# A change to a kernel

A Trainium2 kernel in raw Bass. Each change is traced through the code before it is run; then its result is given, and at the end why.

## The inputs

The reference program's inputs, by name, type and shape:

~~~text
L0_attn_x: float32 [4, 1024, 256]
L0_attn_qkv_w: float32 [256, 768]
L0_attn_qkv_b: float32 [768]
L0_attn_gate_w: float32 [256, 256]
L0_attn_gate_b: float32 [256]
L0_attn_ln_g: float32 [256]
L0_attn_ln_b: float32 [256]
L0_ffn_w_q: float32 [256, 512]
L0_ffn_w_k: float32 [256, 512]
L0_ffn_w_gate: float32 [256, 64]
L0_ffn_value_experts: float32 [8, 8, 256, 64]
L0_ffn_output_experts: float32 [8, 8, 64, 256]
L1_attn_Wq: float32 [256, 256]
L1_attn_bq: float32 [256]
L1_attn_Wk: float32 [256, 256]
L1_attn_bk: float32 [256]
L1_attn_Wv: float32 [256, 256]
L1_attn_bv: float32 [256]
L1_attn_Wo: float32 [256, 256]
L1_attn_bo: float32 [256]
L1_attn_dp_w1: float32 [256, 128]
L1_attn_dp_b1: float32 [128]
L1_attn_ln_g: float32 [128]
L1_attn_ln_b: float32 [128]
L1_attn_dp_w2: float32 [128, 1]
L1_attn_dp_b2: float32 [1]
L1_attn_g_w1: float32 [1, 16]
L1_attn_g_b1: float32 [16]
L1_attn_g_w2: float32 [16, 1]
L1_attn_g_b2: float32 [1]
L1_ffn_w1_w: float32 [1024, 256]
L1_ffn_w1_s: float32 [1024]
L1_ffn_w2_w: float32 [1024, 256]
L1_ffn_w2_s: float32 [1024]
L1_ffn_h1_w: float32 [1024, 1024]
L1_ffn_h1_s: float32 [1024]
L1_ffn_h2_w: float32 [1024, 1024]
L1_ffn_h2_s: float32 [1024]
L1_ffn_w3_w: float32 [256, 1024]
L1_ffn_w3_s: float32 [256]
~~~

## The kernel

This version passes the check below. Parts that the changes do not touch are left out, as marked.

~~~python
from collections import namedtuple
from contextlib import ExitStack
import numpy as np
import concourse.bass as bass
from concourse import mybir
ALU = mybir.AluOpType
ACT = mybir.ActivationFunctionType
F32 = mybir.dt.float32
F32R = mybir.dt.float32r
BF16 = mybir.dt.bfloat16
AX_X = mybir.AxisListType.X
P = 128
D = 256
KC = D // P
SEQS = 4
T = 1024
NT = T // P
HALF = 512
NH = T // HALF
EPS = 1e-5
DEN_EPS = 1e-6
H0, DH0, NE = 8, 64, 8
SCALE0 = DH0 ** -0.5
# ... lines 24 to 29 left out
class Memory:
    def __init__(self, nc, ctx):
        def sb(name, shape, dt=F32):
            return ctx.enter_context(nc.sbuf_tensor("sb_" + name, shape, dt))
        self.ps = ctx.enter_context(nc.psum_tensor("sums", [P, 8 * HALF], F32))
        self.x = sb("x", [P, NT, D])
        self.nx = sb("nx", [P, NT, D])
        self.stats, self.moments = sb("stats", [P, NT, 6]), sb("moments", [P, NT, 2])
        self.sd, self.rstd, self.eps = sb("sd", [P, NT]), sb("rstd", [P, NT]), sb("eps", [P, 1])
        self.ident, self.ident16 = sb("ident", [P, P]), sb("ident16", [P, P], BF16)
        self.mask_kq, self.mask_qk = sb("mask_kq", [P, P], BF16), sb("mask_qk", [P, P], BF16)
        self.weights_copy, self.weights_copied, self.weights_given = None, None, []
        self.misfit = sb("misfit", [P, 1])
# ... lines 43 to 53 left out
def signals(nc, ctx, stage, names):
    return namedtuple(stage, names)(*(ctx.enter_context(nc.semaphore(f"{stage}_{n}")) for n in names.split()))
# ... lines 56 to 58 left out
FETCH = " nx_in nx_stats nx_moments nx_sd nx_chain nx_ready"
ENTRY = " transposed xT_ready x_copied"
def inverse_sd(step, dve, m, r, var, sd):
    step(dve.reciprocal(r, sd))
    step(dve.tensor_tensor(sd, r, r, ALU.mult))
    step(dve.scalar_tensor_tensor(sd, var, m.eps[:, 0:1], sd, ALU.add, ALU.mult))
    step(dve.tensor_scalar(sd, sd, -0.5, 1.5, ALU.mult, ALU.add))
    step(dve.tensor_tensor(r, r, sd, ALU.mult))
def fetch_load(sp, m, s, src):
    sp.dma_start(m.nx[:, :, :], src).then_inc(s.nx_in, 16)
def fetch_stats(dve, m, s):
    dve.wait_ge(s.nx_in, 16)
    for t in range(NT):
        last = dve.bn_stats(m.stats[:, t, :], m.nx[:, t, :])
# ... lines 73 to 77 left out
def fetch_sd(act, m, s):
    act.wait_ge(s.nx_moments, 1)
    act.activation(m.sd[:, :], m.moments[:, :, 1], ACT.Sqrt, bias=m.eps[:, 0:1]).then_inc(s.nx_sd, 1)
def fetch_rstd(dve, m, s):
    dve.wait_ge(s.nx_sd, 1)
    inverse_sd(Chain(dve, s.nx_chain), dve, m, m.rstd[:, :], m.moments[:, :, 1], m.sd[:, :])
def fetch_scale(dve, m, s, t):
    dve.tensor_scalar(m.nx[:, t, :], m.nx[:, t, :], m.moments[:, t, 0:1], m.rstd[:, t:t + 1],
                      ALU.subtract, ALU.mult).then_inc(s.nx_ready, 1)
def fetch_norm(dve, m, s):
# ... lines 88 to 107 stand in the diff
            clear(pool, s)
        @block.sync
        def _(sp):
            copy_weights(sp, m)
def copy_weights(sp, m):
    at = 0
    for given in m.weights_given:
        _p, c, n = given.shape
        sp.dma_start(m.weights_copy[:, at:at + c * n], given.rearrange("p c n -> p (c n)")).then_inc(m.weights_copied, 16)
# ... lines 117 to 119 left out
def entry_transpose(pe, m, s):
    for t in range(NT):
        if t >= ENTRY_BANKS:
            pe.wait_ge(s.xT_ready, t - ENTRY_BANKS + 1)
        for c in range(KC):
            last = pe.transpose(bank(m.ps, t % ENTRY_BANKS, c * P, (c + 1) * P), m.nx[:, t, c * P:(c + 1) * P], m.ident[:, :])
        last.then_inc(s.transposed, 1)
def entry_copy(act, m, s, xT, affine=None):
    for t in range(NT):
# ... lines 129 to 133 left out
        else:
            last = act.copy(xT[:, :, t * P:(t + 1) * P],
                            bank(m.ps, t % ENTRY_BANKS, 0, D).rearrange("p (c q) -> p c q", c=KC))
        last.then_inc(s.xT_ready, 1)
def entry_residual(pool, m, s):
    pool.tensor_copy(m.x[:, :, :], m.nx[:, :, :]).then_inc(s.x_copied, 1)
# ... lines 140 to 146 left out
def layer1(nc, ctx, m, I, src, dst):
    sb = lambda name, shape, dt=F32: ctx.enter_context(nc.sbuf_tensor("l1_" + name, shape, dt))
    wqkv, wgate = sb("wqkv", [P, KC, 3 * D]), sb("wgate", [P, KC, D])
    bqkv, bgate, hbgate = sb("bqkv", [P, 6]), sb("bgate", [P, KC]), sb("hbgate", [P, KC])
    bv, lng, lnb = sb("bv", [P, D]), sb("lng", [P, KC]), sb("lnb", [P, KC])
    qT, kT = sb("qT", [P, KC, T]), sb("kT", [P, KC, T])
    v = sb("v", [P, NT, D + 2])
    gate = sb("gate", [P, 2 * NH, HALF])
    kg = sb("kg", [P, 2 * NH, HALF])
# ... lines 156 to 176 stand in the diff
            s = s1
            @block.gpsimd
            def _(pool):
                clear(pool, s2)
                for j in range(2 * NG):
                    n, c = divmod(j // 2, KC)
                    pool.wait_ge(s.exp_ready, j + 1)
                    out = (kT if j % 2 == 0 else qT)[:, c, n * HALF:(n + 1) * HALF]
                    pool.wait_ge(s.relu_ready, j + 1)
                    pool.tensor_tensor(out, out, neg[:, j, :], ALU.add).then_inc(s.qkT_ready, 1)
            @block.sync
            def _(sp):
                sp.dma_start(m.x[:, :, :], src[b]).then_inc(s.x_in, 16)
                sp.wait_ge(s.x_in, 16)
# ... lines 191 to 216 left out
            def _(act):
                entry_copy(act, m, s, xT, affine=(lng, lnb))
                for g in range(NG):
                    c = g % KC
                    act.wait_ge(s.gate_mm, g + 1)
                    act.activation(gate[:, g, :], bank(m.ps, 2 + g % 2), ACT.Tanh, scale=0.5,
                                   bias=hbgate[:, c:c + 1]).then_inc(s.gate_read, 1)
                    for j in (2 * g, 2 * g + 1):
                        act.wait_ge(s.min_ready, j + 1)
                        act.activation(neg[:, j, :], neg[:, j, :], ACT.Exp).then_inc(s.exp_ready, 1)
            @block.vector
            def _(dve):
                for g in range(NG):
# ... lines 230 to 232 left out
                    dve.tensor_scalar(gate[:, g, :], gate[:, g, :], 0.5, 0.5, ALU.mult, ALU.add).then_inc(s.half_gate, 1)
                    dve.wait_ge(s.half_gate, g + 1)
                    dve.wait_ge(s.qk_mm, 2 * g + 1)
                    dve.scalar_tensor_tensor(kg[:, g, :], bank(m.ps, 4 + g % 2), bqkv[:, 2 + c:3 + c], gate[:, g, :],
                                             ALU.add, ALU.mult).then_inc(s.k_gated, 1)
# ... lines 238 to 247 left out
        with nc.Block() as block:
            s = s2
            @block.gpsimd
            def _(pool):
                clear(pool, s1)
                for k in range(NT):
                    pool.wait_ge(s.score_copied, k + 1)
                    diag = AT[:, k, k * P:(k + 1) * P]
                    pool.affine_select(out=diag, in_=diag, compare_op=ALU.is_ge, fill=0.0, base=0, pattern=[[1, P]],
                                       channel_multiplier=-1).then_inc(s.masked, 1)
# ... lines 258 to 278 left out
            def _(act):
                for k in range(NT):
                    if k == 4:
                        fetch_sd(act, m, s)
                    act.wait_ge(s.score_mm, k + 1)
                    act.copy(AT[:, k, k * P:T], bank(m.ps, 2 * (k % 2), k * P, T)).then_inc(s.score_copied, 1)
            @block.vector
            def _(dve):
                fetch_stats(dve, m, s)
                for t in range(NT):
                    if t == 4:
                        fetch_norm(dve, m, s)
                    dve.wait_ge(s.out_mm, t + 1)
                    dve.tensor_scalar(den[:, t, 0:1], bank(m.ps, 4 + t % 2, D, D + 1), DEN_EPS, None, ALU.add).then_inc(s.den, 1)
                    dve.wait_ge(s.den, t + 1)
                    dve.reciprocal(den[:, t, 1:2], den[:, t, 0:1]).then_inc(s.rden, 1)
                    dve.wait_ge(s.rden, t + 1)
                    dve.scalar_tensor_tensor(y[:, t, :], bank(m.ps, 4 + t % 2, 0, D), den[:, t, 1:2], m.x[:, t, :],
                                             ALU.mult, ALU.add).then_inc(s.y_ready, 1)
            @block.sync
            def _(sp):
                fetch_load(sp, m, s, src[(b + 1) % SEQS])
                store(sp, s, y, dst[b])
    return ld, s0, s1, s2
# ... lines 303 to 309 left out
def layer2(nc, ctx, m, I, src, dst):
    sb = lambda name, shape, dt=F32: ctx.enter_context(nc.sbuf_tensor("l2_" + name, shape, dt))
    wq, wk, wg = sb("wq", [P, KC, H0 * DH0]), sb("wk", [P, KC, H0 * DH0]), sb("wg", [P, KC, H0 * NE])
    prio = sb("prio", [P, NE])
    pick = sb("pick", [P, H0 * NE])
    xT = sb("xT", [P, KC, T])
    vx = sb("vx", [P, NT, H0, P])
    oT = sb("oT", [P, H0 // 2, T])
    N = NT * H0 * NE
# ... lines 319 to 321 left out
    top, win = sb("top", [P, NT * H0]), sb("win", [P, NT * H0])
    sel = sb("sel", [P, H0 // 2 * NE, P], F32R)
    ve, oe = sb("ve", [P, 2, KC, HALF]), sb("oe", [P, NE, D])
    half = lambda odd: slice(DH0 * odd, DH0 * odd + DH0)
    vcol = lambda h: half(h % 2)
    dens = lambda h: half(1 - h % 2)
    by_head = lambda x: x[:, :].rearrange("p (n e) -> p n e", e=NE)
    every = lambda x: x[:, :].unsqueeze(2).to_broadcast([P, NT * H0, NE])
    ld = signals(nc, ctx, "l2_load", "weights ones sel")
    s0 = signals(nc, ctx, "l2_first", FETCH)
    s1 = signals(nc, ctx, "l2_values", VALUES2)
    s2 = signals(nc, ctx, "l2_attn", ATTN2)
    s3 = signals(nc, ctx, "l2_out", OUT2)
    s4 = signals(nc, ctx, "l2_entry", ENTRY2)
    sf = signals(nc, ctx, "l2_next", FETCH)
    def load(sp):
        pairs = [(wq, "wq2"), (wk, "wk2"), (wg, "wg2"), (prio, "prio"), (pick, "pick")]
        for tile, name in pairs:
            sp.dma_start(tile[:], I[name]).then_inc(ld.weights, 16)
# ... lines 341 to 352 stand in the diff
            pe.wait_ge(s4.xT_ready, t)
        for c in range(KC):
            last = pe.transpose(bank(m.ps, ENTRY, c * P, (c + 1) * P), m.nx[:, t, c * P:(c + 1) * P], m.ident[:, :])
        last.then_inc(s4.transposed, 1)
    def entry_take(act, t):
        act.wait_ge(s4.transposed, t + 1)
        act.copy(xT[:, :, t * P:(t + 1) * P], bank(m.ps, ENTRY, 0, D).rearrange("p (c q) -> p c q", c=KC)).then_inc(s4.xT_ready, 1)
    def gate_logits(pe):
        pe.wait_ge(s4.xT_ready, NT)
        for t in range(NT):
            for c in range(KC):
                last = pe.matmul(bank(m.ps, ENTRY, t * 64, t * 64 + 64), xT[:, c, t * P:(t + 1) * P], wg[:, c, :],
                                 start=(c == 0), stop=(c == KC - 1))
        last.then_inc(s4.logits, 1)
    def gate_exp(act):
        act.wait_ge(s4.exp_in, 1)
        act.activation(z[:, :], z[:, :], ACT.Exp).then_inc(s4.exp_out, 1)
    def gate_steps(dve):
        step = Chain(dve, s4.chain)
        def clamped():
            dve.wait_ge(s4.logits, 1)
            dve.tensor_scalar(z[:, :], bank(m.ps, ENTRY), -1.0, CLAMP, ALU.mult, ALU.min).then_inc(s4.exp_in, 1)
        def raised():
            dve.wait_ge(s4.exp_out, 1)
            step(dve.tensor_scalar(z[:, :], z[:, :], 1.0, None, ALU.add))
        return [clamped, lambda: None, raised,
                lambda: step(dve.reciprocal(g[:, :], z[:, :])),
                lambda: step(dve.tensor_reduce(top[:, :], by_head(g), AX_X, ALU.max)),
                lambda: step(dve.tensor_tensor(by_head(first), by_head(g), every(top), ALU.is_equal)),
                lambda: step(dve.tensor_tensor(by_head(first), by_head(first),
                                               prio[:, :].unsqueeze(1).to_broadcast([P, NT * H0, NE]), ALU.mult)),
# ... lines 384 to 404 stand in the diff
    def gates_and_values(own):
        sb = lambda name, shape, dt=F32: own.enter_context(nc.sbuf_tensor("l2a_" + name, shape, dt))
        xhi, xlo = sb("xhi", [P, KC, T], F32R), sb("xlo", [P, KC, T], F32R)
        vhi, vlo = sb("vhi", [P, 2, KC, HALF], F32R), sb("vlo", [P, 2, KC, HALF], F32R)
        VM = 6
        vm = sb("vm", [P, VM, HALF])
        RING = 7
        by_key = lambda x: x.rearrange("p (k e) -> p k e", e=NE)
        order = [(h, t) for h in range(H0) for t in range(NT)]
# ... lines 414 to 417 left out
        with nc.Block() as block:
            @block.sync
            def _(sp):
                for h in range(2, H0):
                    sp.wait_ge(s.ve_lo, h - 1)
                    sp.dma_start(ve[:, h % 2, :, :], I["ve2"][:, :, h]).then_inc((s.even_ve_in, s.odd_ve_in)[h % 2], 16)
            @block.tensor
            def _(pe):
                for n, (h, t) in enumerate(order):
                    if h == 0:
                        pe.wait_ge(s.x_parts, t + 1)
                    if t == 0:
                        pe.wait_ge(s.ve_lo, h + 1)
                    if n >= RING:
                        pe.wait_ge(s.value_masked, n - RING + 1)
                    for c in range(KC):
                        for x, v in ((xhi, vhi), (xhi, vlo), (xlo, vhi)):
                            last = pe.matmul(bank(m.ps, n % RING), x[:, c, t * P:(t + 1) * P], v[:, h % 2, c, :],
                                             start=(c == 0 and x is xhi and v is vhi), stop=(c == KC - 1 and x is xlo))
                    last.then_inc(s.value_mm, 1)
                warm(pe, 7, 8)
            @block.scalar
            def _(act):
                def expert_hi(h):
                    if h >= 2:
                        act.wait_ge((s.even_ve_in, s.odd_ve_in)[h % 2], 16 * (h // 2))
                        act.wait_ge(s.value_mm, NT * (h - 1))
                    act.copy(vhi[:, h % 2, :, :], ve[:, h % 2, :, :]).then_inc(s.ve_hi, 1)
                expert_hi(0)
                for t in range(NT):
                    cols = slice(t * P, (t + 1) * P)
                    act.copy(xhi[:, :, cols], xT[:, :, cols]).then_inc(s.x_hi, 1)
                for h in range(1, H0):
                    expert_hi(h)
            @block.vector
            def _(dve):
                for t in range(NT):
                    cols = slice(t * P, (t + 1) * P)
                    dve.wait_ge(s.x_hi, t + 1)
                    dve.tensor_tensor(xlo[:, :, cols], xT[:, :, cols], xhi[:, :, cols].bitcast(F32), ALU.subtract).then_inc(s.x_parts, 1)
                for n, (h, t) in enumerate(order):
                    dve.wait_ge(s.value_mm, n + 1)
                    if n >= VM:
                        k = n - VM
                        dve.wait_ge(s.pool_v_ready if pooled(k) else s.v_ready, pools_to(k) if pooled(k) else dves_to(k))
                    at = (t * H0 + h) * NE
                    dve.tensor_tensor(by_key(vm[:, n % VM, :]), by_key(bank(m.ps, n % RING)),
                                      gm[:, at:at + NE].unsqueeze(1).to_broadcast([P, DH0, NE]), ALU.mult).then_inc(s.value_masked, 1)
                    if not pooled(n):
                        dve.wait_ge(s.value_masked, n + 1)
                        dve.tensor_reduce(vx[:, t, h, vcol(h)], by_key(vm[:, n % VM, :]), AX_X, ALU.add).then_inc(s.v_ready, 1)
            @block.gpsimd
            def _(pool):
# ... lines 471 to 480 left out
                for n, (h, t) in enumerate(order):
                    if t == 1 and 1 <= h < H0 - 1:
                        expert_lo(h + 1)
                    if pooled(n):
# ... lines 485 to 488 left out
                        pool.tensor_tensor(vx[:, t, h, vcol(h)], slot[:, :, 0], slot[:, :, 1], ALU.add).then_inc(s.pool_v_ready, 1)
    def attention(own, b):
        sb = lambda name, shape, dt=F32: own.enter_context(nc.sbuf_tensor("l2b_" + name, shape, dt))
# ... lines 492 to 494 left out
        ROWS = DH0 + 1
        prob = sb("prob", [P, 2, T])
        mx = sb("mx", [P, H0, NT], F32R)
# ... lines 498 to 507 left out
        ticks = NT * (H0 + 2) + WAIT + 1
# ... lines 509 to 526 left out
        with nc.Block() as block:
            @block.sync
            def _(sp):
                fetch_load(sp, m, sf, src[(b + 1) % SEQS])
                sp.dma_start(oe[:, :, :], I["oe2"][:, 0]).then_inc(s.oe_in, 16)
                for h in range(H0):
                    if h >= 2:
                        sp.wait_ge(carried[h % 2], carried_to(h - 2))
                    if h >= RK:
                        sp.wait_ge(s.score_mm, U * (h - RK + 1))
                    for k in range(NT):
                        t = NT - 1 - k
                        sp.wait_ge(s.max_read, NT * h + k + 1)
                        sp.dma_start(qrow[DH0:ROWS, h % RK, t * P:(t + 1) * P].bitcast(F32),
                                     mx[:, h, t:t + 1].bitcast(F32)).then_inc(carried[h % 2], 16)
                sp.wait_ge(s.oe_in, 16)
# ... lines 543 to 621 left out
            def _(act):
# ... lines 623 to 646 left out
                def head_out(h):
# ... lines 648 to 650 left out
                    act.copy(oT[vcol(h), h // 2, :], bank(m.ps, PV, 0, T, vcol(h))).then_inc(s.o_read, 1)
                for x in range(ticks):
# ... lines 653 to 659 left out
                    if x == 3:
                        for n in range(NH):
                            act.wait_ge(s.gates_turned, n + 1)
                            act.copy(gmT[:, n * HALF:(n + 1) * HALF], bank(m.ps, 3 + n)).then_inc(s.gmT_ready, 1)
# ... lines 664 to 703 left out
            def _(pool):
                clear(pool, s1)
                clear(pool, s4)
                pool.memset(krow[DH0:ROWS, :, :].bitcast(F32), -1.0).then_inc(s.row_ready, 1)
                for h in range(H0):
                    pool.wait_ge(s.o_read, h + 1)
                    pool.wait_ge(s.den_read, h + 1)
                    part = oT[vcol(h), h // 2, :]
                    pool.tensor_tensor(part, part, rden[vcol(h), h % 2, :], ALU.mult).then_inc(s.o_ready, 1)
    def output_experts(own, b):
        sb = lambda name, shape, dt=F32: own.enter_context(nc.sbuf_tensor("l2c_" + name, shape, dt))
        ohi, olo = sb("ohi", [P, 2, NE, D], F32R), sb("olo", [P, 2, NE, D], F32R)
        RT, AHEAD = 4, 3
# ... lines 717 to 733 left out
        with nc.Block() as block:
            @block.sync
            def _(sp):
# ... lines 737 to 741 left out
                for h in range(2):
                    sp.dma_start(ve[:, h, :, :], I["ve2"][:, :, h]).then_inc(s.ve_in, 16)
# ... lines 744 to 746 left out
                for c in range(1, H0 // 2):
                    sp.wait_ge(s.oe_lo, 2 * c)
                    sp.dma_start(oe[:, :, :], I["oe2"][:, c]).then_inc(oe_in[c], 16)
# ... lines 750 to 757 left out
            def _(pool):
                clear(pool, s2)
                for i in range(len(blocks)):
                    pool.wait_ge(s.routed_hi, i + 1)
                    if i >= RT:
                        pool.wait_ge(s.out_mm, i - RT + 1)
                    pool.tensor_tensor(rlo[:, i % RT, :], routed[:, i % RT, :], rhi[:, i % RT, :].bitcast(F32),
                                       ALU.subtract).then_inc(s.routed_lo, 1)
            @block.scalar
            def _(act):
                def expert_hi(c, j):
# ... lines 769 to 773 left out
                    act.copy(ohi[:, c % 2, es, :], oe[:, es, :]).then_inc(s.oe_hi, 1)
                expert_hi(0, 0)
                expert_hi(0, 1)
                for i in range(len(blocks)):
# ... lines 778 to 784 left out
                    act.copy(rhi[:, i % RT, :], routed[:, i % RT, :]).then_inc(s.routed_hi, 1)
# ... lines 786 to 789 left out
                    if i == EXP_AT:
                        gate_exp(act)
                    if i in check_at:
# ... lines 793 to 796 left out
                        act.copy(rounded[:, j % 2, :], word[:, j % 2, :]).then_inc(s.weight_rounded, 1)
            @block.vector
            def _(dve):
                gates = gate_steps(dve)
# ... lines 801 to 807 left out
                for i, (c, e, n) in enumerate(blocks):
# ... lines 809 to 815 left out
                    dve.tensor_tensor(routed[:, i % RT, :], oT[:, c, n * HALF:(n + 1) * HALF], bank(m.ps, 4 + i % MASKS),
                                      ALU.mult).then_inc(s.routed, 1)
# ... lines 818 to 838 left out
                dve.tensor_tensor(m.misfit[:, :], m.misfit[:, :], worst[:, CHECKS:], ALU.max).then_inc(s.worst, 1)
# ... lines 840 to 843 left out
            def _(pe):
                for i in range(len(blocks) + AHEAD):
                    if i < len(blocks):
# ... lines 847 to 849 left out
                        pe.matmul(bank(m.ps, 4 + i % MASKS), sel[:, c * NE + e, :], gmT[:, n * HALF:(n + 1) * HALF],
                                  start=True, stop=True).then_inc(s.mask_mm, 1)
                    if i >= AHEAD:
# ... lines 853 to 856 left out
                        for j in range(HALF // P):
                            t, cols = n * (HALF // P) + j, slice(j * P, (j + 1) * P)
                            for r, w in ((rhi, ohi), (rhi, olo), (rlo, ohi)):
                                last = pe.matmul(m.ps[:, t * D:(t + 1) * D], r[:, k % RT, cols], w[:, c % 2, e, :],
                                                 start=(c == e == 0 and t % 2 == 0 and r is rhi and w is ohi),
                                                 stop=(c == H0 // 2 - 1 and e == NE - 1 and r is rlo), skip_group_check=True)
                        last.then_inc(s.out_mm, 1)
                    if i in turn_at:
                        pe.wait_ge(sf.nx_ready, turn_at[i] + 1)
                        entry_turn(pe, turn_at[i])
                    if i == LOGITS_AT:
                        gate_logits(pe)
# ... lines 869 to 875 left out
    return ld, s0, s1, s2, s3, s4, sf
# ... lines 877 to 880 left out
def layer3(nc, ctx, m, I, src, dst):
    sb = lambda name, shape, dt=F32: ctx.enter_context(nc.sbuf_tensor("l3_" + name, shape, dt))
# ... lines 883 to 885 left out
    QC = H1 // HPC
    HF = 128
    GF = 16
    wq, wk, wv, wo = sb("wq", [P, KC, D]), sb("wk", [P, KC, D]), sb("wv", [P, KC, D]), sb("wo", [P, KC, D])
    bq, bk, bv, bo = sb("bq", [P, KC]), sb("bk", [P, KC]), sb("bv", [P, D]), sb("bo", [P, D])
    w1 = sb("w1", [P, KC, HF])
    hv = sb("hv", [P, 4, HF])
# ... lines 893 to 899 stand in the diff
    qst, kst = sb("qst", [P, QC, T], F32R), sb("kst", [P, QC, T], F32R)
    vx = sb("vx", [P, NT, H1, 2 * DH1])
    ld = signals(nc, ctx, "l3_load", "weights ones select")
    s0 = signals(nc, ctx, "l3_first", FETCH)
    s1 = signals(nc, ctx, "l3_proj", PROJ3)
    s2 = signals(nc, ctx, "l3_attn", ATTN3)
    s3 = signals(nc, ctx, "l3_out", OUT3)
    sf = signals(nc, ctx, "l3_next", FETCH)
    with ExitStack() as own:
        given = own.enter_context(nc.sbuf_tensor("l3_select_given", [P, 2 * 2 * 4 * P], F32))
        given_pick = own.enter_context(nc.sbuf_tensor("l3_pick_given", [P, 2, P], F32))
        given_mask = own.enter_context(nc.sbuf_tensor("l3_mask_given", [P, 2, 2, P], F32))
        def load(sp):
            pairs = [(wq, "wq3"), (wk, "wk3"), (wv, "wv3"), (wo, "wo3"), (bq, "bq3"), (bk, "bk3"), (bv, "bv3"), (bo, "bo3"),
                     (w1, "w13"), (hv, "hv3"), (gv, "gv3"), (b2, "b23"), (krow, "krow3"), (given_pick, "rowpick3"),
                     (given_mask, "rowmask3")]
            for tile, name in pairs:
# ... lines 917 to 932 stand in the diff
        RZ = 4
        z, zhi, zlo = sb("z", [P, RZ, HALF]), sb("zhi", [P, RZ, HALF], F32R), sb("zlo", [P, RZ, HALF], F32R)
        v = sb("v", [P, NT, D])
        h = sb("h", [P, NT, HF])
        g = sb("g", [P, NT, GF])
        st, mom, sd, r = sb("st", [P, NT, 6]), sb("mom", [P, NT, 2]), sb("sd", [P, NT]), sb("r", [P, NT])
        drift, gate = sb("drift", [P, NT]), sb("gate", [P, NT])
        items = [(c, n, kind) for c in range(KC) for n in range(NH) for kind in (0, 1)]
        VECTOR_FROM = 3
        by_vector = lambda j: j % 2 == 1 and j // 2 >= VECTOR_FROM
        vectors_to = lambda j: sum(by_vector(jj) for jj in range(j + 1))
# ... lines 944 to 952 left out
        with nc.Block() as block:
            @block.tensor
            def _(pe):
# ... lines 956 to 972 left out
                for i, (c, n, kind) in enumerate(items):
# ... lines 974 to 976 left out
                    for j in (2 * i, 2 * i + 1):
                        if j >= 2:
                            k = j - 2
                            pe.wait_ge(s.dve_stacked if by_vector(k) else s.act_stacked,
                                       vectors_to(k) if by_vector(k) else scalars_to(k))
                        for a in range(2):
                            r = 2 * (j % 2) + a
                            pe.matmul(bank(m.ps, r), select[:, kind, 0, r, :], zhi[:, i % RZ, :], start=True, stop=False)
                            last = pe.matmul(bank(m.ps, r), select[:, kind, 1, r, :], zlo[:, i % RZ, :], start=False, stop=True)
# ... lines 986 to 995 left out
                for _ in range(WARM):
                    pe.matmul(bank(m.ps, PROJ), select[:, 0, 0, 0, :], select[:, 0, 0, :, :], start=True, stop=True)
            @block.scalar
            def _(act):
                entry_copy(act, m, s, xT)
                act.wait_ge(s.var_ready, NT)
                act.activation(sd[:, :], mom[:, :, 1], ACT.Sqrt, bias=m.eps[:, 0:1]).then_inc(s.sd_ready, 1)
# ... lines 1003 to 1013 left out
                for i in range(len(items)):
                    if i + 2 < len(items):
                        split(i + 2)
                    for j in (2 * i, 2 * i + 1):
                        if not by_vector(j):
# ... lines 1019 to 1022 left out
                            else:
                                act.copy(to, got).then_inc(s.act_stacked, 1)
# ... lines 1025 to 1034 left out
            def _(pool):
                clear(pool, s3)
                clear(pool, sf)
                entry_residual(pool, m, s)
                for i in range(len(items)):
                    pool.wait_ge(s.z_ready, i + 1)
                    pool.tensor_tensor(zlo[:, i % RZ, :], z[:, i % RZ, :], zhi[:, i % RZ, :].bitcast(F32),
                                       ALU.subtract).then_inc(s.lo_ready, 1)
            @block.vector
            def _(dve):
# ... lines 1045 to 1058 left out
                def gated(t):
                    dve.wait_ge(s.v_read, t + 1)
                    dve.tensor_scalar(vx[:, t, :, 0:DH1], v[:, t, :].rearrange("p (h k) -> p h k", h=H1), gate[:, t:t + 1],
                                      None, ALU.mult).then_inc(s.vx_ready, 1)
# ... lines 1063 to 1096 left out
    def attention(own, oraw, b):
        sb = lambda name, shape, dt=F32: own.enter_context(nc.sbuf_tensor("l3b_" + name, shape, dt))
# ... lines 1099 to 1139 left out
        with nc.Block() as block:
            @block.sync
            def _(sp):
                for u, (p, n) in enumerate(subs):
                    if u >= 2:
                        sp.wait_ge(shifted[u % 2], carried(u - 2))
                    for j in range(TPH):
                        if n:
                            sp.wait_ge(s.combined, combined_to(u, j))
                        else:
                            sp.wait_ge(s.max_read, last_tile(u) - TPH + j + 2)
                        at = n * HALF + j * P
                        for a in range(2):
                            sp.dma_start(qst[R * a + R // 2:R * a + R // 2 + 1, p, at:at + P].bitcast(F32),
                                         peak[:, u % RP, a, j:j + 1].bitcast(F32)).then_inc(shifted[u % 2], 16)
                fetch_load(sp, m, sf, src[(b + 1) % SEQS])
# ... lines 1156 to 1230 left out
            def _(act):
                def out(c):
                    g, n = chunks[c]
                    act.wait_ge(s.pv_mm, steps.index((c, keys[n][-1])) + 1)
                    act.copy(oraw[:, g, n * HALF:(n + 1) * HALF], bank(m.ps, PV)).then_inc(s.o_read, 1)
# ... lines 1236 to 1249 left out
            def _(dve):
                for i, (u, t, lo, hi) in enumerate(tiles):
                    p, n = subs[u]
                    out = (peak[:, u % RP] if n == 0 else (low if lo == 0 else high)[:, u % 2])[:, :, t % TPH]
                    if n == 0 and u >= RP:
                        dve.wait_ge(shifted[u % 2], carried(u - RP))
                    dve.wait_ge(s.max_mm, i + 1)
                    dve.reduce_max(out, max_pair(i)[:, :, 0:hi - lo], AX_X).then_inc(s.max_read, 1)
                    joined = slice(0, TPH - 1) if t % TPH == TPH - 2 else slice(TPH - 1, TPH)
                    if n and hi == (t + 1) * P and t % TPH >= TPH - 2:
                        dve.wait_ge(s.max_read, i + 1)
                        if u >= RP:
                            dve.wait_ge(shifted[u % 2], carried(u - RP))
                        dve.tensor_tensor(peak[:, u % RP, :, joined], low[:, u % 2, :, joined], high[:, u % 2, :, joined],
                                          ALU.max).then_inc(s.combined, 1)
                fetch_stats(dve, m, sf)
            @block.gpsimd
            def _(pool):
                clear(pool, s1)
    def output(own, oraw, b):
        sb = lambda name, shape, dt=F32: own.enter_context(nc.sbuf_tensor("l3c_" + name, shape, dt))
# ... lines 1271 to 1275 left out
        with nc.Block() as block:
# ... lines 1277 to 1304 left out
            def _(act):
                fetch_sd(act, m, sf)
                for t in range(NT):
                    act.wait_ge(s.turned_back, t + 1)
                    if t >= 2:
                        act.wait_ge(s.out_mm, t - 1)
                    act.copy(oT[:, t % 2, :, :], bank(m.ps, 2 + t % 2, 0, D).rearrange("p (c q) -> p c q", c=KC)).then_inc(s.oT_ready, 1)
            @block.vector
            def _(dve):
                dve.tensor_tensor(m.x[:, :, :], m.x[:, :, :], bo[:, :].unsqueeze(1).to_broadcast([P, NT, D]), ALU.add).then_inc(s.bias_added, 1)
                for step in range(NT + 2):
                    if step < NT:
# ... lines 1317 to 1323 left out
                        dve.tensor_tensor(o[:, t % 2, :].rearrange("p (h k) -> p h k", h=H1), heads[:, :, 0:DH1],
                                          rden[:, t % 2, :].unsqueeze(2).to_broadcast([P, H1, DH1]), ALU.mult).then_inc(s.o_ready, 1)
# ... lines 1326 to 1335 left out
            def _(pool):
                clear(pool, s2)
            @block.sync
            def _(sp):
                store(sp, s, y, dst[b])
# ... lines 1341 to 1355 left out
def layer4(nc, ctx, m, I, src, dst):
    sb = lambda name, shape, dt=F32: ctx.enter_context(nc.sbuf_tensor("l4_" + name, shape, dt))
    weights = [sb(name, [P, c, n], F32R) for name, c, n in WEIGHTS4]
# ... lines 1359 to 1362 left out
    ones = sb("ones", [P, 1])
    xhi, xlo = sb("xhi", [P, 2, KC, HALF], F32R), sb("xlo", [P, 2, KC, HALF], F32R)
    uhi, ulo = sb("uhi", [P, 2, HC, HALF], F32R), sb("ulo", [P, 2, HC, HALF], F32R)
    RT, RB, OUTS = 3, 6, HALF // P
    UNITS = SEQS * NH
    OUT = 6
    sil, made = sb("sil", [P, 2, HALF]), sb("made", [P, RT, HALF])
# ... lines 1370 to 1372 left out
    ld = signals(nc, ctx, "l4_load", LOAD4)
# ... lines 1374 to 1388 left out
    with nc.Block() as block:
        @block.tensor
        def _(pe):
            pe.wait_ge(ld.ones, 1)
            pe.matmul(bank(m.ps, 0, 0, 1, slice(0, 1)), m.misfit[:, :], ones[:, :], start=True,
                      stop=True).then_inc(ld.total, 1)
            def entry(n, j):
# ... lines 1396 to 1400 left out
                pe.wait_ge(s.nx_ready, t + 1)
# ... lines 1402 to 1408 left out
            misfit = pe.value_load(flag[0:1, 0:1])
# ... lines 1410 to 1462 left out
        def _(act):
            def next_sd(n):
                act.wait_ge(s.nx_moments, n + 1)
                act.activation(m.sd[:, half_tiles(n)], m.moments[:, half_tiles(n), 1], ACT.Sqrt,
                               bias=m.eps[:, 0:1]).then_inc(s.nx_sd, 1)
# ... lines 1468 to 1471 left out
            def hi_part(n, stage, o, ready, count):
                act.wait_ge(ready, count)
                k = chunk(n, stage, o)
                act.copy(uhi[:, slot(n, stage), o, :], made[:, k % RT, :]).then_inc(s.hi_ready, 1)
# ... lines 1476 to 1479 left out
            for n in range(UNITS):
# ... lines 1481 to 1490 left out
                if n:
                    act.wait_ge(s.y_moments, n)
                    act.activation(ysd[:, (n - 1) % 2, :], ymom[:, (n - 1) % 2, :, 1], ACT.Sqrt,
                                   bias=m.eps[:, 0:1]).then_inc(s.y_sd, 1)
# ... lines 1495 to 1507 left out
            act.activation(ysd[:, (UNITS - 1) % 2, :], ymom[:, (UNITS - 1) % 2, :, 1], ACT.Sqrt,
                           bias=m.eps[:, 0:1]).then_inc(s.y_sd, 1)
        @block.vector
        def _(dve):
# ... lines 1512 to 1522 left out
            def next_norm(n):
                dve.wait_ge(s.nx_sd, n + 1)
                inverse_sd(x_step, dve, m, m.rstd[:, half_tiles(n)], m.moments[:, half_tiles(n), 1], m.sd[:, half_tiles(n)])
                for t in range(OUTS * (n % 2), OUTS * (n % 2) + OUTS):
                    dve.tensor_scalar(m.nx[:, t, :], m.nx[:, t, :], m.moments[:, t, 0:1], m.rstd[:, t:t + 1],
                                      ALU.subtract, ALU.mult).then_inc(s.nx_ready, 1)
# ... lines 1529 to 1534 left out
            def split(n, stage, o):
                k = chunk(n, stage, o)
                dve.wait_ge(s.hi_ready, k + 1)
                dve.tensor_tensor(ulo[:, slot(n, stage), o, :], made[:, k % RT, :], uhi[:, slot(n, stage), o, :].bitcast(F32),
                                  ALU.subtract).then_inc(s.h_ready, 1)
            def outputs(n):
                dve.wait_ge(s.x_copied, n + 1)
                for j in range(OUTS):
                    t, there = n * OUTS + j, OUTS * (n % 2) + j
                    dve.wait_ge(s.out_mm, t + 1)
                    dve.tensor_tensor(out[:, j % 2, :], bank(m.ps, OUT + t % 2, 0, D), s3v[:, :], ALU.mult).then_inc(s.scaled, 1)
# ... lines 1546 to 1553 left out
            def normed(n):
                dve.wait_ge(s.y_sd, n + 1)
                inverse_sd(y_step, dve, m, yr[:, n % 2, :], ymom[:, n % 2, :, 1], ysd[:, n % 2, :])
                for j in range(OUTS):
                    there = OUTS * (n % 2) + j
                    dve.tensor_scalar(m.x[:, there, :], m.x[:, there, :], ymom[:, n % 2, j, 0:1], yr[:, n % 2, j:j + 1],
                                      ALU.subtract, ALU.mult).then_inc(s.y_ready, 1)
            dve.memset(ones[:, :], 1.0).then_inc(ld.ones, 1)
# ... lines 1562 to 1568 left out
            for n in range(UNITS):
                for o in range(HC):
# ... lines 1571 to 1575 left out
                    dve.scalar_tensor_tensor(made[:, k % RT, :], bank(m.ps, i % RB), scale[:, 1, o:o + 1],
                                             sil[:, (HC * n + o) % 2, :], ALU.mult, ALU.mult).then_inc(s.mul_ready, 1)
# ... lines 1578 to 1591 left out
        def _(pool):
            def residual(n):
                pool.wait_ge(s.nx_ready, OUTS * (n + 1))
                if n >= 2:
                    pool.wait_ge(y_out[n % 2], 16 * 2 * (n // 2))
                pool.tensor_copy(m.x[:, half_tiles(n), :], m.nx[:, half_tiles(n), :]).then_inc(s.x_copied, 1)
            residual(0)
            for n in range(UNITS):
                for o in range(HC):
                    k = chunk(n, 0, o)
                    pool.wait_ge(s.hi_ready, k + 1)
                    pool.tensor_tensor(ulo[:, slot(n, 0), o, :], made[:, k % RT, :], uhi[:, slot(n, 0), o, :].bitcast(F32),
                                       ALU.subtract).then_inc(s.h0_ready, 1)
                if n + 1 < UNITS:
                    residual(n + 1)
        @block.sync
        def _(sp):
            def load(n):
# ... lines 1610 to 1612 left out
                sp.dma_start(m.nx[:, half_tiles(n), :], src[n // NH][:, half_tiles(n), :]).then_inc(nx_in[n % 2], 16)
# ... lines 1614 to 1618 left out
            load(0)
            sp.wait_ge(m.weights_copied, 16 * len(WEIGHTS4))
            column = 0
            for weight, come, (_name, c, width) in zip(weights, arrived, WEIGHTS4):
# ... lines 1623 to 1625 left out
                if come is ld.w2_in:
                    sp.dma_start(scale[:], I["scale4"]).then_inc(ld.scales_in, 16)
                    sp.dma_start(s3v[:], I["s34"]).then_inc(ld.scales_in, 16)
                    load(1)
            load(2)
            for n in range(UNITS):
                if n + 3 < UNITS:
                    load(n + 3)
                store(n)
            for parity in range(2):
                sp.wait_ge(y_out[parity], 16 * UNITS // 2 * 2)
    return ld, s
def program(nc, I, layers, src, scratch):
# ... lines 1639 to 1660 stand in the diff
        rows = lambda dram: dram.rearrange("(b t p) d -> b p t d", b=SEQS, p=P)
        here = src
        for layer, there in zip(layers, scratch):
            with ExitStack() as own:
                used = layer(nc, own, m, I, rows(here), rows(there))
                with nc.Block() as block:
                    @block.gpsimd
                    def _(pool):
                        for stage in used:
                            clear(pool, stage)
# ... lines 1671 to 1677 left out
def constants():
    k, q = np.meshgrid(np.arange(P), np.arange(P), indexing="ij")
    hidden = np.float32(-2.0 ** 100)
    return {
        "ident": np.eye(P, dtype=np.float32), "mask_kq": np.where(q < k, hidden, np.float32(0.0)),
        "mask_qk": np.where(k < q, hidden, np.float32(0.0)),
    }
def layout1(i):
    return {
        "wqkv": lay(i["L0_attn_qkv_w"]), "wgate": lay(i["L0_attn_gate_w"]), "bqkv": by_partition(i["L0_attn_qkv_b"]),
        "bgate": by_partition(i["L0_attn_gate_b"]), "bv": to_all(i["L0_attn_qkv_b"][2 * D:]),
        "lng": by_partition(i["L0_attn_ln_g"]), "lnb": by_partition(i["L0_attn_ln_b"]),
    }
def layout2(i):
    pick = np.zeros((P, H0 // 2, NE, 2), np.float32)
    for c in range(H0 // 2):
        for e in range(NE):
            for a in range(2):
                pick[(2 * c + a) * NE + e::H0 * NE, c, e, a] = 1.0
    ve = i["L0_ffn_value_experts"].transpose(2, 1, 3, 0)
    oe = i["L0_ffn_output_experts"].reshape(NE, H0 // 2, P, D).transpose(2, 1, 0, 3)
    return {
        "wq2": lay(i["L0_ffn_w_q"]), "wk2": lay(i["L0_ffn_w_k"]), "wg2": lay(i["L0_ffn_w_gate"]),
        "ve2": lay(ve.reshape(D, -1)).reshape(P, KC, H0, NE * DH0), "oe2": oe,
        "prio": to_all(np.arange(NE, 0, -1, dtype=np.float32)),
        "pick": pick.reshape(P, -1),
    }
def layout3(i):
    out = np.arange(P)
    copy = out % (4 * DH1) // DH1
    select = np.zeros((P, 2, 2, 4, P), np.float32)
    for r in range(4):
        source = (2 * r + out // (4 * DH1)) * DH1 + out % DH1
        for kind, lo in ((0, copy == 1), (1, copy == 3)):
            used = copy != 2
            select[source[used], kind, lo[used].astype(int), r, out[used]] = 1.0
    krow = np.where(out % (4 * DH1) == 2 * DH1, np.float32(-1.0), np.float32(0.0)).reshape(P, 1)
    row = np.arange(P) % HPART
    rowpick, rowmask = np.zeros((P, 2, P), np.float32), np.zeros((P, 2, 2, P), np.float32)
    for part in range(2):
        rowpick[np.arange(P), part, row + HPART * part] = 1.0
        rowmask[:, 0, part, :] = constants()["mask_qk"][row + HPART * part, :]
        rowmask[:, 1, part, :] = constants()["mask_kq"][row + HPART * part, :]
    return {
# ... lines 1722 to 1727 left out
        "select3": select.reshape(P, -1), "krow3": krow, "rowpick3": rowpick, "rowmask3": rowmask,
# ... lines 1729 to 1736 left out
def kernel(**inputs):
    import concourse.bacc as bacc
    from concourse.bass_utils import run_bass_kernel_spmd
    given = {name: np.asarray(a) for name, a in inputs.items()}
    arrays = {"tokens": given["L0_attn_x"].reshape(SEQS * T, D), **constants(), **layout1(given), **layout2(given),
              **layout3(given), **layout4(given)}
    arrays = {name: np.ascontiguousarray(a) for name, a in arrays.items()}
    nc = bacc.Bacc("TRN2", target_bir_lowering=False, num_devices=1)
    I = {name: nc.dram_tensor(name, a.shape, mybir.dt.from_np(a.dtype), kind="ExternalInput").ap() for name, a in arrays.items()}
    scratch = [nc.dram_tensor(f"sums{n}", (SEQS * T, D), F32, kind="Internal").ap() for n in range(1, 4)]
    out = nc.dram_tensor("normed", (SEQS * T, D), F32, kind="ExternalOutput").ap()
    program(nc, I, [layer1, layer2, layer3, layer4], I["tokens"], [*scratch, out])
    got = run_bass_kernel_spmd(nc, [arrays], core_ids=[0]).results[0]["normed"]
    return got.reshape(SEQS, T, D)
~~~

## The check

Each version is built for the chip and then run in the instruction-level simulator with its race detector on. The run must end, and the outputs must be finite and agree with the reference within bounds. A version can fail by a data race, a semaphore race, a deadlock, NaN or inf, wrong values, a read of memory that it has not written, or a refusal by the build. The simulator fills memory that was never written with NaN and refuses most reads of bytes that still belong to an earlier tile.

## Change 1, to the kernel above

~~~diff
--- before.py
+++ after.py
@@ -88,20 +88,33 @@
     fetch_rstd(dve, m, s)
     for t in range(NT):
         fetch_scale(dve, m, s, t)
-def fetch_first(nc, m, s, src, load, prepare):
+def fetch_first(nc, m, s, src, load, begin=None, by_tensor=None, by_vector=None, by_scalar=None, by_pool=None):
     with nc.Block() as block:
         @block.sync
         def _(sp):
             fetch_load(sp, m, s, src)
             load(sp)
+        @block.tensor
+        def _(pe):
+            if by_tensor:
+                by_tensor(pe)
         @block.vector
         def _(dve):
+            if begin:
+                begin(dve)
             fetch_stats(dve, m, s)
             fetch_norm(dve, m, s)
-            prepare(dve)
+            if by_vector:
+                by_vector(dve)
         @block.scalar
         def _(act):
             fetch_sd(act, m, s)
+            if by_scalar:
+                by_scalar(act)
+        @block.gpsimd
+        def _(pool):
+            if by_pool:
+                by_pool(pool)
     with nc.Block() as block:
         @block.gpsimd
         def _(pool):
@@ -156,21 +169,31 @@
     neg = sb("neg", [P, 4 * NH, HALF])
     AT = sb("AT", [P, NT, T])
     den = sb("den", [P, NT, 2])
-    ld = signals(nc, ctx, "l1_load", "weights ones hb")
+    ld = signals(nc, ctx, "l1_load", "consts made weights ones hb")
     s0 = signals(nc, ctx, "l1_first", FETCH)
     xT, y = sb("xT", [P, KC, T]), sb("y", [P, NT, D])
     s1 = signals(nc, ctx, "l1_proj", PROJ1)
     s2 = signals(nc, ctx, "l1_attn", ATTN1)
     def load(sp):
+        for tile, name in ((m.ident[:, :], "ident"), (m.x[:, 0, 0:P], "mask_kq"), (m.x[:, 1, 0:P], "mask_qk")):
+            sp.dma_start(tile, I[name]).then_inc(ld.consts, 16)
         pairs = [(wqkv, "wqkv"), (wgate, "wgate"), (bqkv, "bqkv"), (bgate, "bgate"), (bv, "bv"), (lng, "lng"), (lnb, "lnb")]
         for tile, name in pairs:
             sp.dma_start(tile[:], I[name]).then_inc(ld.weights, 16)
         sp.wait_ge(ld.weights, 16 * len(pairs))
-    def prepare(dve):
-        dve.memset(v[:, :, D:D + 2], 1.0).then_inc(ld.ones, 1)
-        dve.wait_ge(ld.weights, 16 * 7)
-        dve.tensor_scalar(hbgate[:, :], bgate[:, :], 0.5, None, ALU.mult).then_inc(ld.hb, 1)
-    fetch_first(nc, m, s0, src[0], load, prepare)
+    def begin(dve):
+        dve.memset(m.eps[:, :], EPS).then_inc(ld.made, 1)
+        dve.memset(m.misfit[:, :], 0.0).then_inc(ld.made, 1)
+        dve.wait_ge(ld.made, 2)
+    def by_pool(pool):
+        pool.memset(v[:, :, D:D + 2], 1.0).then_inc(ld.ones, 1)
+        pool.wait_ge(ld.consts, 48)
+        pool.tensor_copy(m.ident16[:, :], m.ident[:, :]).then_inc(ld.made, 1)
+        pool.tensor_copy(m.mask_kq[:, :], m.x[:, 0, 0:P]).then_inc(ld.made, 1)
+        pool.tensor_copy(m.mask_qk[:, :], m.x[:, 1, 0:P]).then_inc(ld.made, 1)
+        pool.wait_ge(ld.weights, 16 * 7)
+        pool.tensor_scalar(hbgate[:, :], bgate[:, :], 0.5, None, ALU.mult).then_inc(ld.hb, 1)
+    fetch_first(nc, m, s0, src[0], load, begin=begin, by_pool=by_pool)
     NG = KC * NH
     with nc.Fori(0, SEQS) as b:
         with nc.Block() as block:
@@ -341,12 +364,6 @@
         for h in range(2):
             sp.dma_start(ve[:, h, :, :], I["ve2"][:, :, h]).then_inc(ld.weights, 16)
         sp.wait_ge(ld.weights, 16 * (len(pairs) + 2))
-    def prepare(dve):
-        dve.memset(vx[:, :, :, :], 1.0).then_inc(ld.ones, 1)
-        dve.wait_ge(ld.weights, 16 * 7)
-        dve.tensor_copy(sel[:, :, :].rearrange("p n (a k) -> p (n a) k", a=2),
-                        pick[:, :].unsqueeze(2).to_broadcast([P, H0 * NE, DH0])).then_inc(ld.sel, 1)
-    fetch_first(nc, m, s0, src[0], load, prepare)
     ENTRY = 7
     def entry_turn(pe, t):
         if t:
@@ -384,21 +401,25 @@
                 lambda: step(dve.tensor_reduce(win[:, :], by_head(first), AX_X, ALU.max)),
                 lambda: step(dve.tensor_tensor(by_head(first), by_head(first), every(win), ALU.is_equal)),
                 lambda: dve.tensor_tensor(gm[:, :], first[:, :], g[:, :], ALU.mult).then_inc(s4.gm_ready, 1)]
-    with nc.Block() as block:
-        @block.tensor
-        def _(pe):
-            for t in range(NT):
-                entry_turn(pe, t)
-            gate_logits(pe)
-        @block.scalar
-        def _(act):
-            for t in range(NT):
-                entry_take(act, t)
-            gate_exp(act)
-        @block.vector
-        def _(dve):
-            for gate_step in gate_steps(dve):
-                gate_step()
+    def by_tensor(pe):
+        for t in range(NT):
+            pe.wait_ge(s0.nx_ready, t + 1)
+            entry_turn(pe, t)
+        pe.wait_ge(ld.weights, 16 * 7)
+        gate_logits(pe)
+    def by_vector(dve):
+        for gate_step in gate_steps(dve):
+            gate_step()
+    def by_scalar(act):
+        for t in range(NT):
+            entry_take(act, t)
+        gate_exp(act)
+    def by_pool(pool):
+        pool.memset(vx[:, :, :, :], 1.0).then_inc(ld.ones, 1)
+        pool.wait_ge(ld.weights, 16 * 7)
+        pool.tensor_copy(sel[:, :, :].rearrange("p n (a k) -> p (n a) k", a=2),
+                         pick[:, :].unsqueeze(2).to_broadcast([P, H0 * NE, DH0])).then_inc(ld.sel, 1)
+    fetch_first(nc, m, s0, src[0], load, by_tensor=by_tensor, by_vector=by_vector, by_scalar=by_scalar, by_pool=by_pool)
     def warm(pe, at, times):
         for _ in range(times):
             pe.matmul(bank(m.ps, at), sel[:, 0, :], sel[:, 0:HALF // P, :], start=True, stop=True)
@@ -893,7 +914,6 @@
     gv = sb("gv", [P, 3, GF])
     b2 = sb("b2", [P, 2])
     select = sb("select", [P, 2, 2, 4, P], F32R)
-    identr = sb("identr", [P, P], F32R)
     krow = sb("krow", [P, 1])
     rowpick = sb("rowpick", [P, 2, P], BF16)
     rowmask_qk, rowmask_kq = sb("rowmask_qk", [P, 2, P], BF16), sb("rowmask_kq", [P, 2, P], BF16)
@@ -917,16 +937,15 @@
                 sp.dma_start(tile[:], I[name]).then_inc(ld.weights, 16)
             sp.dma_start(given[:, :], I["select3"]).then_inc(ld.weights, 16)
             sp.wait_ge(ld.weights, 16 * (len(pairs) + 1))
-        def prepare(dve):
-            dve.memset(vx[:, :, :, :], 1.0).then_inc(ld.ones, 1)
-            dve.wait_ge(ld.weights, 16 * 16)
-            dve.tensor_copy(select[:, :, :, :, :].rearrange("p a b r n -> p (a b r n)"),
-                            given[:, :]).then_inc(ld.select, 1)
-            dve.tensor_copy(rowpick[:, :, :], given_pick[:, :, :]).then_inc(ld.select, 1)
-            dve.tensor_copy(rowmask_qk[:, :, :], given_mask[:, 0, :, :]).then_inc(ld.select, 1)
-            dve.tensor_copy(rowmask_kq[:, :, :], given_mask[:, 1, :, :]).then_inc(ld.select, 1)
-            dve.tensor_copy(identr[:, :], m.ident[:, :]).then_inc(ld.select, 1)
-        fetch_first(nc, m, s0, src[0], load, prepare)
+        def by_pool(pool):
+            pool.memset(vx[:, :, :, :], 1.0).then_inc(ld.ones, 1)
+        def by_scalar(act):
+            act.wait_ge(ld.weights, 16 * 16)
+            act.copy(select[:, :, :, :, :].rearrange("p a b r n -> p (a b r n)"), given[:, :]).then_inc(ld.select, 1)
+            act.copy(rowpick[:, :, :], given_pick[:, :, :]).then_inc(ld.select, 1)
+            act.copy(rowmask_qk[:, :, :], given_mask[:, 0, :, :]).then_inc(ld.select, 1)
+            act.copy(rowmask_kq[:, :, :], given_mask[:, 1, :, :]).then_inc(ld.select, 1)
+        fetch_first(nc, m, s0, src[0], load, by_scalar=by_scalar, by_pool=by_pool)
     def projections(own):
         sb = lambda name, shape, dt=F32: own.enter_context(nc.sbuf_tensor("l3a_" + name, shape, dt))
         xT = sb("xT", [P, KC, T])
@@ -1639,22 +1658,6 @@
     with ExitStack() as ctx:
         sb = lambda name, shape, dt=F32: ctx.enter_context(nc.sbuf_tensor("sb_" + name, shape, dt))
         m = Memory(nc, ctx)
-        mask_kq, mask_qk = m.nx[:, 0, 0:P], m.nx[:, 1, 0:P]
-        ld = signals(nc, ctx, "load", "consts made")
-        with nc.Block() as block:
-            @block.sync
-            def _(sp):
-                for tile, name in ((m.ident[:, :], "ident"), (mask_kq, "mask_kq"), (mask_qk, "mask_qk")):
-                    sp.dma_start(tile, I[name]).then_inc(ld.consts, 16)
-                sp.wait_ge(ld.consts, 48)
-            @block.vector
-            def _(dve):
-                dve.memset(m.eps[:, :], EPS).then_inc(ld.made, 1)
-                dve.memset(m.misfit[:, :], 0.0).then_inc(ld.made, 1)
-                dve.wait_ge(ld.consts, 48)
-                dve.tensor_copy(m.ident16[:, :], m.ident[:, :]).then_inc(ld.made, 1)
-                dve.tensor_copy(m.mask_kq[:, :], mask_kq).then_inc(ld.made, 1)
-                dve.tensor_copy(m.mask_qk[:, :], mask_qk).then_inc(ld.made, 1)
         m.weights_copied = ctx.enter_context(nc.semaphore("weights_copied"))
         m.weights_copy = nc.dram_tensor("weights_copy", (P, sum(c * n for _name, c, n in WEIGHTS4)), F32, kind="Internal").ap()
         m.weights_given = [I[name] for name, _c, _n in WEIGHTS4]
~~~

### Trace

**Step 1. The hunks, in order.**
- `fetch_first`: `prepare` goes. It gains `begin` (vector, before `fetch_stats`) and optional tails on tensor, vector, scalar and gpsimd, all in one block with the fetch.
- `layer1`: `ld` gains `consts` and `made`. `load` adds three DMAs into `m.ident`, `m.x[:, 0, 0:P]` and `m.x[:, 1, 0:P]`. `begin` sets `m.eps` and `m.misfit`. `by_pool` sets `v`'s ones, `ident16`, both masks and `hbgate`.
- `vx` and `sel` move to gpsimd.
- `layer3`: `identr` goes. The four constant copies move to scalar, and the `vx` memset moves to gpsimd.
- `program`: the block that loaded and made the constants goes.

**Step 2. Layer 1, sync queue.** `fetch_load` sends `src[0]` into `m.nx`, `nx_in` +16. Three constant DMAs then raise `consts` to 48, and seven weight DMAs raise `weights` to 112. Could the masks be staged over live data? Staging moved from `m.nx` to `m.x`. Nothing printed in this block writes `m.x` otherwise. The first later write is `sp.dma_start(m.x[:, :, :], src[b])` in the `Fori`, blocks later. The two destinations are disjoint. Each constant and weight wait asks for the full total, 48 or 16 * 7, so shares of several DMAs cannot pass it early. That matches what the Trainium skill's DMA page says about sharing a completion semaphore: only the full count means the data landed.

**Step 3. Layer 1, gpsimd.** The `v` memset needs no input. After `consts >= 48`, three copies read `m.ident`, `m.x[:, 0, 0:P]` and `m.x[:, 1, 0:P]`, all fp32 in SBUF, and write bf16 tiles in SBUF. No operand is in PSUM. Each copy reads DMA-written bytes, not the output of an earlier Pool instruction, so the cross-core hazard between Pool instructions does not arise. `hbgate` reads `bgate` after `weights >= 112`, with seven pairs. These data accesses are sound.

**Step 4. Layer 1, vector, and the semaphore `made`.** The lines in `begin`:
`dve.memset(m.eps[:, :], EPS).then_inc(ld.made, 1)`
`dve.memset(m.misfit[:, :], 0.0).then_inc(ld.made, 1)`
`dve.wait_ge(ld.made, 2)`
and in `by_pool`, three times: `.then_inc(ld.made, 1)`.

Who can bring `made` to 2? The vector engine supplies two increments and gpsimd three, on one semaphore, total 5. The question is whether something holds gpsimd's increments back until the vector wait has passed.

Gpsimd's first copy waits only for `ld.consts`, raised by DMAs that wait on nothing from the vector engine. No wait on gpsimd names any event raised after `dve.wait_ge(ld.made, 2)`. Legal interleavings:
- eps, misfit: `made` = 2, both constants written.
- eps, `ident16`: `made` = 2, misfit not known to be complete.
- `ident16`, `mask_kq`: `made` = 2, neither memset known to be complete.

So different sets of increments can meet the wait, and the gpsimd increments are not ordered with it. In time the three DMAs, queued behind the 1 MiB load, are far slower than two small memsets, so the memsets would usually be what meets the wait. That is timing, not an order.

The removed block also incremented `made` from the vector engine, but no wait on `made` is printed there. The wait is new, and so is the second incrementing engine.

**Step 5. What hangs on that wait.** `act.activation(m.sd..., bias=m.eps[:, 0:1])` waits for `nx_moments`, raised by the vector engine after `begin`. The order eps-write to eps-read across engines runs through that increment, not through `wait_ge(ld.made, 2)`. `inverse_sd` also reads `m.eps` on the vector engine.

**Step 6. Layer 2, tensor and scalar.** `s0.nx_ready` rises by one per `fetch_scale`.
- t = 0: wait 1, transpose `m.nx[:, 0]` into bank 7, `transposed` = 1. Scalar copies it to `xT`, `xT_ready` = 1.
- t = 3: waits `nx_ready >= 4` and `xT_ready >= 3`, so bank 7 has been evacuated.
- t = 7: `nx_ready >= 8`, `xT_ready >= 7`.

Does scalar block something the tensor engine needs? `fetch_sd` comes first, waits on `nx_moments`, then `entry_take` begins. The vector engine finishes `fetch_norm` before the gate steps, so no cycle forms. `gate_logits` waits `xT_ready >= 8` and `weights >= 112`: five pairs plus two `ve` loads make seven DMAs.

**Step 7. Layer 2, vector and gpsimd.** `clamped` waits `logits >= 1`, so bank 7 is complete. `prio` has no direct wait on the vector engine, but the logits increment follows the tensor engine's `weights >= 112`, and that chain covers it. `exp_in` and `exp_out` pair with `gate_exp`. `sel` reads `pick` after `weights >= 112`; `vx` is written only by the memset here. `s0` is cleared in the block after, when every wait on `nx_ready` has ended. `fetch_first` is called after the helpers it uses are defined.

**Step 8. Layer 3.** Fifteen pairs and `select3` make 16 DMAs, and `act.wait_ge(ld.weights, 16 * 16)` matches. The scalar copies read `given`, `given_pick` and `given_mask` inside the `ExitStack` that owns them, and write SBUF. `ld.select` now totals 4; no printed wait asks for 5. No printed line uses `identr`; lines left out cannot be checked.

**Step 9. The removed `program` block.** Its readers: `m.ident` is first read by transposes in layer 1's loop, after the fetch block. `m.eps` is covered in step 5. `m.misfit` is read much later. Nothing printed waits on the old `load_made`.

**Step 10. Weighing.** Layers 2 and 3 appear sound, as do the new DMA counts. The fault is `dve.wait_ge(ld.made, 2)`, which gpsimd's unordered increments of the same semaphore can meet. The lack of order holds on every schedule and lies in the kernel's first block. The forecast is that the race detector reports a semaphore race on `made` first. A pass remains possible if it judges only the increments that arrived before the wait passed.

Verdict before the run: it fails with a semaphore race (chance of passing: 12 in 100).

### Result

The version failed with a semaphore race.

~~~text
SemaphoreRace: Pool (I-116) increments semaphore 102:l1_load_made from 2 to 3 and is not ordered after DVE (I-71)'s wait for it >= 2, which can be met by DVE (I-68) (incremented it to 1), DVE (I-69) (incremented it to 2) and also by DVE (I-68) (incremented it to 1) and this update: on hardware the wait may pass after either.
~~~

## Trying a fix

Step 4 found this fault. I-68 and I-69 are the two memsets in `begin`, I-71 is `dve.wait_ge(ld.made, 2)`, and I-116 is a gpsimd copy's increment of `l1_load_made` from 2 to 3. The vector wait needs a count that only its memsets raise.

~~~diff
--- before.py
+++ after.py
@@ -170,5 +170,5 @@
     AT = sb("AT", [P, NT, T])
     den = sb("den", [P, NT, 2])
-    ld = signals(nc, ctx, "l1_load", "consts made weights ones hb")
+    ld = signals(nc, ctx, "l1_load", "consts begun made weights ones hb")
     s0 = signals(nc, ctx, "l1_first", FETCH)
     xT, y = sb("xT", [P, KC, T]), sb("y", [P, NT, D])
@@ -183,7 +183,7 @@
         sp.wait_ge(ld.weights, 16 * len(pairs))
     def begin(dve):
-        dve.memset(m.eps[:, :], EPS).then_inc(ld.made, 1)
-        dve.memset(m.misfit[:, :], 0.0).then_inc(ld.made, 1)
-        dve.wait_ge(ld.made, 2)
+        dve.memset(m.eps[:, :], EPS).then_inc(ld.begun, 1)
+        dve.memset(m.misfit[:, :], 0.0).then_inc(ld.begun, 1)
+        dve.wait_ge(ld.begun, 2)
     def by_pool(pool):
         pool.memset(v[:, :, D:D + 2], 1.0).then_inc(ld.ones, 1)
~~~

Only the two memsets raise `begun`, so a count of 2 means both have finished. Gpsimd alone raises `made`, on which no printed line waits. The patch takes one more semaphore in layer 1, and `begun` is cleared with the rest of `ld` if `clear` covers every field. The remaining risk is a fault in layers 2 or 3 that the first one hid, such as a left-out wait for a fifth `ld.select`. Chance of passing: 87 in 100.

The patched version passed the check.

The pass confirms that counting the two memsets on `begun` removes the race, and that no second fault in layers 2 or 3 stops the simulator; the patched version was not run on a chip. The fifth `ld.select` wait was a guess at left-out lines, and nothing bore it out. The patch cures the fault, adds no order between engines and gives up no overlap. The vector wait did not strictly need a count that only its memsets raise: a gpsimd wait for `made >= 2` before its copies should also serve, but would add order.

## Why change 1 failed

The rule that decides the case comes from how a semaphore wait counts: it sees a total, not the engine behind it. An increment that the wait did not count, and that could stand in for one it counted, is safe only when ordered after the wait or after the increments it counted. Before the change, the vector engine raised `made` alone, and no wait on it is printed.

On a chip an early pass of the wait is possible but not run. An early pass leaves a memset unconfirmed at that point, but `m.eps` is read on scalar only after `nx_moments`, which the vector engine raises after `begin`. The DMAs that feed the Pool copies queue behind a 1 MiB load, so likely timing hides it.

The trace in hindsight. Step 4 decided it: its interleaving "eps, `ident16`" is very likely the pair that the message objects to, since the reported increment is the first from Pool and `ident16` is copied first.

A sentence of step 9 is false: it says that `m.ident` is first read by the transposes in layer 1's loop, but `pool.tensor_copy(m.ident16[:, :], m.ident[:, :])` reads it in the fetch block, as step 3 says. That read follows `pool.wait_ge(ld.consts, 48)`, so the slip does no harm.

Step 8's remark on `identr` rests partly on left-out lines, as it says, and so does step 9's on later readers. The patched version passed with only the two memset increments and their wait moved, which settles the doubts left in steps 8 and 9 for the simulator. Step 10 allowed that a detector might judge only the increments that arrived before the wait passed. The message shows that it does not, since it objects to an increment from 2 to 3 although the two memsets had already met the wait.

To carry over. For each wait for at least a count, list every increment of its semaphore by engine, and check that each one that the wait is not meant to count is ordered after the wait or after the increments that the wait counts.
